# A change to a kernel

A Trainium2 kernel in raw Bass. Each change is traced through the code before it is run; then its result is given, and at the end why.

## The inputs

The reference program's inputs, by name, type and shape:

~~~text
x: float32 [32, 32, 512]
cond_128: float32 [32, 128]
fside_S_0: float32 [32]
L0_cond_weight: float32 [32, 8, 9]
L0_cond_c_weight: float32 [32, 128]
L0_ffn_gate_w: float32 [512, 8]
L0_ffn_up_w: float32 [512, 1024]
L0_ffn_down_w: float32 [1024, 512]
L0_ffn_fc1_w: float32 [512, 256]
L0_ffn_fc2_w: float32 [256, 512]
L0_ffn_expert_w: float32 [256, 256]
L0_ffn_ln_gamma: float32 [512]
L0_ffn_ln_beta: float32 [512]
L1_cond_W0: float32 [128, 128]
L1_cond_b0: float32 [128]
L1_cond_W1: float32 [128, 128]
L1_cond_b1: float32 [128]
L1_cond_W2: float32 [128, 8]
L1_cond_b2: float32 [8]
L1_cond_weight: float32 [8, 32, 32, 1]
L1_cond_bias_k: float32 [8, 32]
L1_ffn_W: float32 [512, 512]
L1_ffn_b: float32 [512]
L1_ffn_Wq: float32 [256, 512]
L1_ffn_Wk: float32 [256, 512]
L1_ffn_A: float32 [8, 16, 512]
L1_ffn_Bm: float32 [8, 512, 16]
~~~

## The kernel

This version passes the check below. Parts that the changes do not touch are left out, as marked.

~~~python
import math
from contextlib import ExitStack
import concourse.bass as bass
from concourse import mybir
F32 = mybir.dt.float32
F32R = mybir.dt.float32r
ALU = mybir.AluOpType
ACT = mybir.ActivationFunctionType
AX_X = mybir.AxisListType.X
P = 128
BANK = 512
def bass_adaln_ffn(
# ... lines 13 to 41 left out
):
    N, C, L = x.shape
    CD = cond_128.shape[1]
    INT = L0_ffn_up_w.shape[1]
    LAT = L0_ffn_fc1_w.shape[1]
    NE = L0_ffn_gate_w.shape[1]
    KT = L0_cond_weight.shape[2]
    CG = L0_cond_weight.shape[1]
    KE, CHID = L1_cond_W2.shape[1], L1_cond_W0.shape[1]
    E, R, _ = L1_ffn_A.shape
    DK = L1_ffn_Wq.shape[0] // E
    EPS = 1e-5
    SPT = P // C
    TILES = N // SPT
    HALVES = 2
    TPH = TILES // HALVES
    NPH = N // HALVES
    TOKH = TPH * P
    PH = L // P
    IC = INT // P
    LC = LAT // P
    G = C // CG
# ... lines 64 to 66 left out
    QKW = QW + HH
    NWIN = 3
    XW = P + 2
    NR = 3
# ... lines 71 to 74 left out
    with ExitStack() as ctx:
        def sb(name, shape, dt=F32, scope=ctx):
            return scope.enter_context(nc.sbuf_tensor(name, shape, dt))
        def sem(name):
            return ctx.enter_context(nc.semaphore(name))
        PS = ctx.enter_context(nc.psum_tensor("PS", [P, 8, BANK], F32))
        D = [PS[:, b, :] for b in range(4)]
        U = [PS[:, 4, :], PS[:, 5, :]]
        M = [PS[:, 6, :], PS[:, 7, :]]
        QK = [(U[0], U[1]), (M[0], M[1])]
        ident = sb("ident", [P, P])
        ones_r = sb("ones_r", [P, P], F32R)
        ones = sb("ones", [P, P])
        X = sb("X", [P, TILES, L])
        XS = sb("XS", [P, NPH, XW])
        wconv = sb("wconv", [P, NWIN, P])
        up_hi = sb("up_hi", [P, IC, PH, P], F32R)
        up_lo = sb("up_lo", [P, IC, PH, P], F32R)
        dn_hi = sb("dn_hi", [P, IC, L], F32R)
        dn_lo = sb("dn_lo", [P, IC, L], F32R)
# ... lines 95 to 97 left out
        ex_lo = sb("ex_lo", [P, LC, L], F32R)
        gate = sb("gate", [P, PH, NE])
        gate_hl = sb("gate_hl", [P, PH, P], F32R)
# ... lines 101 to 107 stand in the diff
        H_lo = sb("H_lo", [P, PH, TOKH], F32R)
        tf = sb("tf", [P, 2, PH, P])
        sbc = sb("sbc", [P, TOKH])
# ... lines 111 to 121 left out
        pr = sb("pr", [P, QW])
        hw = sb("hw", [P, P])
        hwT_hi = sb("hwT_hi", [P, 2, P], F32R)
        hwT_lo = sb("hwT_lo", [P, 2, P], F32R)
        sm = sb("sm", [P, 2, 4, E])
        with ExitStack() as early:
            def se(name, shape):
# ... lines 129 to 137 stand in the diff
            exraw = se("exraw", [P, LC, LAT])
            W0 = se("W0", [CD, CHID])
            W1 = se("W1", [CHID, CHID])
            W2 = se("W2", [CHID, KE])
            b0 = se("b0", [CHID, 1])
            b1 = se("b1", [CHID, 1])
            b2 = se("b2", [N, KE])
# ... lines 145 to 159 stand in the diff
        lat_hi = sb("lat_hi", [P, LC, TOKH], F32R)
        lat_lo = sb("lat_lo", [P, LC, TOKH], F32R)
        diag_hi, diag_lo = lat_hi[:, 0], lat_hi[:, 1]
        with ExitStack() as raw:
            up_raw = sb("up_raw", [P, PH, INT], F32, raw)
            dn_raw = sb("dn_raw", [P, IC, L], F32, raw)
            fc_raw = sb("fc_raw", [P, PH, LAT], F32, raw)
            fc2 = sb("fc2", [P, LC, L], F32, raw)
        qkT_hi = sb("qkT_hi", [P, PH, 2, QKW], F32R)
        qkT_lo = sb("qkT_lo", [P, PH, 2, QKW], F32R)
        wT_hi = sb("wT_hi", [P, PH, L], F32R)
        wT_lo = sb("wT_lo", [P, PH, L], F32R)
        bT_hi = sb("bT_hi", [P, L], F32R)
# ... lines 173 to 182 stand in the diff
        ld_fs = sem("ld_fs")
        ld_wc = sem("ld_wc")
        ld_x = [sem(f"ld_x{i}") for i in range(4)]
        ld_ex = sem("ld_ex")
        ld_fc2 = sem("ld_fc2")
        ld_up = [sem(f"ld_up{i}") for i in range(2)]
        ld_fc = sem("ld_fc")
# ... lines 190 to 195 stand in the diff
        ld_qk = sem("ld_qk")
        ld_ab = sem("ld_ab")
        s_ones = sem("s_ones")
        s_ident = sem("s_ident")
        s_zero = sem("s_zero")
# ... lines 201 to 209 stand in the diff
        s_B0p = sem("s_B0p")
        s_B0 = sem("s_B0")
        s_exTp = sem("s_exTp")
        s_exTh = sem("s_exTh")
        s_exT = sem("s_exT")
        s_fc2h = sem("s_fc2h")
# ... lines 216 to 219 left out
        s_c1p = sem("s_c1p")
        s_c1 = sem("s_c1")
        s_c2p = sem("s_c2p")
        s_c2 = sem("s_c2")
        s_lgp = sem("s_lgp")
        s_att = sem("s_att")
# ... lines 226 to 234 stand in the diff
        s_B1p = sem("s_B1p")
        s_B1 = sem("s_B1")
        s_uph = sem("s_uph")
# ... lines 238 to 245 left out
        xs_v = sem("xs_v")
        xs_a = sem("xs_a")
        s_conv = sem("s_conv")
        s_tf = sem("s_tf")
        s_Hh = sem("s_Hh")
        s_H = sem("s_H")
        s_gatez = sem("s_gatez")
        s_gateh = sem("s_gateh")
        s_gate = sem("s_gate")
# ... lines 255 to 321 left out
        def wg_turned(g):
            flat = fc_raw[:].rearrange("p a b -> p (a b)") if g < G0 else qk_raw[:].rearrange("p c a q -> p (c a q)")
# ... lines 324 to 328 left out
        def groups_after(h, c):
            if h == 0:
                return [c - PH] if c >= PH else []
            return {4: [G0], 5: [G0 + 1, G0 + 2], 6: [G0 + 3, G0 + 4], 7: [G0 + 5]}.get(c, [])
        def conv_bank(T):
            return ((U[0], U[1], D[2], D[3]), (U[0], U[1], M[0], M[1]))[T // TPH][T % TPH]
        def mix_bank(T):
            return (M[T] if T < 2 else D[T % TPH]).rearrange("p (c t) -> p c t", c=PH)
        def bcast_mid(ap, n):
            return ap.unsqueeze(1).broadcast_to([ap.shape[0], n, *ap.shape[1:]])
        def down_done(eng, i):
            h, c = divmod(i, IC)
            if c == IC - 1:
                eng.wait_ge(s_ffn, TPH * (h + 1))
# ... lines 343 to 354 stand in the diff
            dst = XS[C * j:C * (j + 1), a * SPT:b * SPT, 1:1 + P]\
                .rearrange("p (t s) m -> p t s m", s=SPT)[:, :, s]
            if eng is nc.vector:
                return nc.vector.tensor_copy(dst, src)
            return nc.scalar.activation(dst, src, ACT.Copy)
        @block.sync
        def _(sp):
            def load_x(i):
                t0, t1 = XPARTS[i]
                sp.dma_start(X[:, t0:t1, :], xt_dram[:, t0:t1, :]).then_inc(ld_x[i], 16)
            load_x(0)
# ... lines 366 to 383 stand in the diff
            for i in range(2):
                cs = slice(i * IC // 2, (i + 1) * IC // 2)
                sp.dma_start(dn_raw[:, cs, :], dnv[:, cs, :]).then_inc(ld_dn[i], 16)
            load_x(3)
            sp.dma_start(gamma[:], L0_ffn_ln_gamma.partition_broadcast(P)).then_inc(ld_gb, 16)
            sp.dma_start(rowb[:], L0_ffn_ln_beta.partition_broadcast(P)).then_inc(ld_gb, 16)
            def load_blocks(dst, w, sem_):
                wv = w.rearrange("(j c) (p a r) -> a p c j r", c=C, p=PH, r=C)
                for a in range(PH):
                    for p in range(PH):
                        sp.dma_start(dst[C * a:C * (a + 1), p].rearrange("c (j r) -> c j r", r=C), wv[a, p])\
                            .then_inc(sem_, 16)
            for i, w in enumerate((L1_ffn_Wq, L1_ffn_Wk)):
                load_blocks(qk_raw[:, :, i], w, ld_qk)
            sp.wait_ge(s_conv, TILES)
            load_blocks(w_raw, L1_ffn_W, ld_w)
            sp.wait_ge(s_H, TILES)
# ... lines 401 to 407 left out
            sp.wait_ge(s_xb, TILES)
            sp.dma_start(rowb[:], L1_ffn_b.partition_broadcast(P)).then_inc(ld_b, 16)
            for T in range(TILES):
                sp.wait_ge(s_fin, T + 1)
                sp.dma_start(out_dram[:, T, :], X[:, T, :]).then_inc(s_out, 16)
            sp.wait_ge(s_out, 16 * TILES)
        @block.gpsimd
        def _(pool):
            nc.gpsimd.memset(ident[:], 0.0).then_inc(s_ident, 1)
            nc.gpsimd.memset(wc_pad[:], 0.0).then_inc(s_zero, 1)
            pool.wait_ge(s_ident, 1)
            nc.gpsimd.affine_select(out=ident[:], in_=ident[:], compare_op=ALU.not_equal, fill=1.0, base=0,
                                    pattern=[[-1, P]], channel_multiplier=1).then_inc(s_ident, 1)
            nc.gpsimd.memset(gmask[:], 1.0).then_inc(s_gmask, 1)
            pool.wait_ge(s_gmask, 1)
            nc.gpsimd.affine_select(out=gmask[:], in_=gmask[:], compare_op=ALU.is_ge, fill=0.0, base=0,
                                    pattern=[[-CG, G]], channel_multiplier=1).then_inc(s_gmask, 1)
            pool.wait_ge(s_gmask, 2)
            nc.gpsimd.affine_select(out=gmask[:], in_=gmask[:], compare_op=ALU.is_ge, fill=0.0, base=CG - 1,
# ... lines 427 to 435 stand in the diff
            pool.wait_ge(s_fc2h, 1)
            nc.gpsimd.tensor_tensor(fc2_lo, fc2[:], fc2_hi.bitcast(F32), ALU.subtract).then_inc(s_fc2, 1)
            pool.wait_ge(s_fch, 1)
            nc.gpsimd.tensor_tensor(fc_lo[:], fc_raw[:], fc_hi[:].bitcast(F32), ALU.subtract).then_inc(s_fc, 1)
            def split_dn(c):
                pool.wait_ge(s_dnh, c + 1)
                nc.gpsimd.tensor_tensor(dn_lo[:, c, :], dn_raw[:, c, :], dn_hi[:, c, :].bitcast(F32),
                                        ALU.subtract).then_inc(s_dn, 1)
# ... lines 444 to 447 left out
            for s in range(SPT):
                if s:
                    pool.wait_ge(s_BD, s)
                nc.gpsimd.tensor_copy(BD[C * s:C * (s + 1), :, C * s:C * (s + 1)],
                                      agg.rearrange("p o (t s) -> p s t o", s=SPT)[:, s]).then_inc(s_BD, 1)
            pool.wait_ge(s_BD, SPT)
            def add_beta(T):
# ... lines 455 to 462 stand in the diff
                pool.wait_ge(s_mv, T + 1)
                if T >= TPH:
                    pool.wait_ge(s_x1, T - TPH + 1)
                nc.gpsimd.tensor_scalar(ve[:, t:t + 1], mv[:, t, 1:2], EPS, 1.0, ALU.add, ALU.mult)\
# ... lines 467 to 469 left out
            def add_bias(h):
                for t in range(TPH):
                    T = h * TPH + t
                    pool.wait_ge(s_yp, T + 1)
                    nc.gpsimd.tensor_tensor(X[:, T, :], X[:, T, :], rowb[:], ALU.add).then_inc(s_x1b, 1)
# ... lines 475 to 490 left out
            for T in range(TPH, TILES):
# ... lines 492 to 496 left out
        def _(act):
            act.dma_start(wc_nat[:], L0_cond_weight).then_inc(ld_wc, 16)
            act.dma_start(cw_nat[:], L0_cond_c_weight).then_inc(ld_c, 16)
            act.wait_ge(s_ones, 1)
# ... lines 501 to 507 stand in the diff
            def split_dn(c):
                act.wait_ge(ld_dn[c // (IC // 2)], 16)
# ... lines 510 to 517 stand in the diff
                    act.wait_ge(s_sq, i)
                nc.scalar.activation(relu[:], U[i % 2], ACT.Relu).then_inc(s_relu, 1)
            def up_split(i):
# ... lines 521 to 523 left out
                nc.scalar.activation(R_hi[i % NR], U[i % 2], ACT.Copy).then_inc(s_Rh, 1)
            def scale_rows(h):
                act.wait_ge(s_sbp, h + 1)
                nc.scalar.activation(sbc[:], M[0], ACT.Copy).then_inc(s_sb, 1)
            def diag_low(h):
                act.wait_ge(s_suml, h + 1)
                for t in range(TPH):
                    last = nc.scalar.activation(diag_lo[:, t * P:(t + 1) * P], ident[:], ACT.Copy,
                                                scale=ssum_lo[:, t:t + 1].bitcast(F32))
                last.then_inc(s_diagl, 1)
            def gate_copy(h):
# ... lines 535 to 537 left out
                nc.scalar.activation(sbc[0:2 * NE, :], M[0][0:2 * NE, :], ACT.Copy).then_inc(s_gTs, 1)
            def lat_split(n):
                act.wait_ge(s_lats, n + 1)
                if n == 0:
                    act.wait_ge(s_BD, SPT)
                nc.scalar.activation(lat_hi[:, n % LC], M[(n + 1) % LC], ACT.Copy).then_inc(s_lath, 1)
            def group_split(g):
                act.wait_ge(s_wgt, g + 1)
# ... lines 546 to 585 stand in the diff
                    nc.scalar.activation(B1[:, i * BANK:(i + 1) * BANK], D[2 + i], ACT.Copy).then_inc(s_B1, 1)
            for h in range(HALVES):
                i0 = h * IC
                if h:
                    for t in range(TPH):
                        split_H(TPH + t)
# ... lines 592 to 639 left out
            def hw_split(T):
# ... lines 641 to 643 left out
                nc.scalar.activation(hwT_hi[:, T % 2], QK[T % 2][0][:, 0:P], ACT.Copy).then_inc(s_hwh, 1)
# ... lines 645 to 658 left out
            _, b, c, d = range(TILES - 4, TILES)
# ... lines 660 to 665 left out
            hw_split(d)
        @block.vector
# ... lines 668 to 693 stand in the diff
                dve.wait_ge(s_gp, h + 1)
                parts = M[1][:, 0:TPH * 2 * NE].rearrange("p (t v e) -> p t e v", t=TPH, v=2)
                nc.vector.reduce_sum(logit[:], parts, AX_X).then_inc(s_logit, 1)
                dve.wait_ge(s_logit, h + 1)
                for t in range(TPH):
                    last = nc.vector.max(top[:, t], logit[:, t])
                last.then_inc(s_top, 1)
                dve.wait_ge(s_top, h + 1)
                nc.vector.tensor_tensor(ssum[:].unsqueeze(2), top[:, :, 0:1], top[:, :, 1:2], ALU.add)\
# ... lines 703 to 706 left out
                nc.vector.tensor_tensor(ssum_lo[:], ssum[:], ssum_hi[:].bitcast(F32), ALU.subtract).then_inc(s_suml, 1)
                for t in range(TPH):
                    last = nc.vector.tensor_scalar(diag_hi[:, t * P:(t + 1) * P], ident[:],
                                                   ssum_hi[:, t:t + 1].bitcast(F32), None, ALU.mult)
                last.then_inc(s_diag, 1)
            def up_square(i):
                dve.wait_ge(s_relu, i + 1)
                nc.vector.tensor_tensor(U[i % 2], U[i % 2], relu[:], ALU.mult).then_inc(s_sq, 1)
            def up_split(i):
                dve.wait_ge(s_Rh, i + 1)
                nc.vector.tensor_tensor(R_lo[i % NR], U[i % 2], R_hi[i % NR].bitcast(F32),
                                        ALU.subtract).then_inc(s_R, 1)
            def lat_scale(n):
# ... lines 720 to 722 left out
                nc.vector.tensor_tensor(b, b, sbc[:], ALU.mult).then_inc(s_lats, 1)
# ... lines 724 to 742 left out
            def norm_stats(T):
                dve.wait_ge(s_ffn, T + 1)
                nc.vector.bn_stats(st6[:, T % 2], D[T % TPH]).then_inc(s_bn, 1)
# ... lines 746 to 752 left out
                nc.vector.scalar_tensor_tensor(D[T % TPH], D[T % TPH], mv[:, T % TPH, 0:1], gamma[:],
                                               ALU.subtract, ALU.mult).then_inc(s_cen, 1)
            def norm_apply(T):
# ... lines 756 to 758 left out
                nc.vector.scalar_tensor_tensor(X[:, T, :], D[T % TPH], rstd[:, T % TPH:T % TPH + 1], X[:, T, :],
                                               ALU.mult, ALU.add).then_inc(s_x1, 1)
            nc.vector.memset(ones[:], 1.0).then_inc(s_ones, 1)
# ... lines 762 to 764 left out
            nc.vector.tensor_tensor(
                wc_pad[:, PH - 1:PH - 1 + KT, :].rearrange("p k (g i) -> p k g i", g=G),
# ... lines 767 to 797 stand in the diff
            dve.wait_ge(s_att, 1)
# ... lines 799 to 829 stand in the diff
                    nc.vector.transpose(agg[:, b * (C // 2):(b + 1) * (C // 2), :].rearrange("i o n -> i (o n)"),
                                        D[b][0:C, :]).then_inc(s_agg, 1)
            for h in range(HALVES):
                i0 = h * IC
                if h:
# ... lines 835 to 839 left out
                    add_ctx(TPH)
                    norm_apply(2)
                    split_H(TPH)
                    for T in range(TPH + 1, TILES):
                        add_ctx(T)
                        split_H(T)
                    norm_stats(3)
# ... lines 847 to 853 stand in the diff
                    turn_agg()
                up_square(i0 + 1)
                up_split(i0 + 1)
                if h == 0:
                    split_up(5)
                up_square(i0 + 2)
                up_split(i0 + 2)
                for n in range(LC):
                    if h == 0:
                        split_up(6 + n)
# ... lines 864 to 872 left out
            def y_bias(T):
                dve.wait_ge(s_yp, T + 1)
                b = mix_bank(T)
                nc.vector.tensor_tensor(b, b, bcast_mid(B1[:, T * P:(T + 1) * P], PH), ALU.add).then_inc(s_yb, 1)
            def y_split(T):
                hs = slice(T % TPH * P, (T % TPH + 1) * P)
                dve.wait_ge(s_Yh, T + 1)
                nc.vector.tensor_tensor(H_lo[:, :, hs], mix_bank(T), H_hi[:, :, hs].bitcast(F32),
                                        ALU.subtract).then_inc(s_Y, 1)
# ... lines 882 to 891 left out
            def weigh(T):
# ... lines 893 to 898 left out
                for a in range(2):
                    last = nc.vector.scalar_tensor_tensor(
# ... lines 901 to 955 left out
        def _(pe):
# ... lines 957 to 960 left out
            def conv(T):
                if T == TPH:
                    pe.wait_ge(s_R, IC)
# ... lines 964 to 980 stand in the diff
                last.then_inc(s_gT, 1)
# ... lines 982 to 990 stand in the diff
                last.then_inc(s_gp, 1)
            def up(i, part=None):
                h, c = divmod(i, IC)
                if h == 0:
                    pe.wait_ge(s_up, c + 1)
                if part is None:
# ... lines 997 to 1003 stand in the diff
                    last = mm3(U[i % 2][:, part], up_hi[:, c, p], up_lo[:, c, p], H_hi[:, p, part],
                               H_lo[:, p, part], p == 0, p == PH - 1)
                if part.stop == TOKH:
                    last.then_inc(s_upp, 1)
            def scale_rows(h):
                pe.wait_ge(s_diag, h + 1)
                pe.wait_ge(s_diagl, h + 1)
                nc.tensor.matmul(M[0], ones_r[:], diag_hi, start=True, stop=False)
                nc.tensor.matmul(M[0], ones_r[:], diag_lo, start=False, stop=True).then_inc(s_sbp, 1)
            def latent(n):
# ... lines 1014 to 1020 left out
                for p in range(PH):
                    last = mm3(M[(n + 1) % LC], fc_hi[:, p, c * P:(c + 1) * P], fc_lo[:, p, c * P:(c + 1) * P],
                               H_hi[:, p], H_lo[:, p], p == 0, p == PH - 1)
                last.then_inc(s_latp, 1)
            def down(i):
# ... lines 1026 to 1029 left out
                for t in range(TPH):
# ... lines 1031 to 1037 left out
                    last = mm3(D[t], R_hi[i % NR][:, ts], R_lo[i % NR][:, ts], dn_hi[:, c], dn_lo[:, c],
# ... lines 1039 to 1049 left out
            def mix(T):
# ... lines 1051 to 1059 left out
                for p in range(PH):
                    last = nc.tensor.matmul(mix_bank(T)[:, p, :], X[:, T, p * P:(p + 1) * P], BD[:, T],
                                            start=True, stop=True)
                last.then_inc(s_yp, 1)
            def qk(T):
# ... lines 1065 to 1070 left out
                for a in range(2):
                    for p in range(PH):
                        last = mm3(QK[T % 2][a][:, 0:QKW], H_hi[:, p, ts], H_lo[:, p, ts],
                                   qkT_hi[:, p, a], qkT_lo[:, p, a], p == 0, p == PH - 1)
                last.then_inc(s_qkp, 1)
# ... lines 1076 to 1081 left out
            def turn_hw(T):
                pe.wait_ge(s_hw, T + 1)
                nc.tensor.transpose(QK[T % 2][0][:, 0:P], hw[:], ident[:]).then_inc(s_hwp, 1)
            def combine(T):
                pe.wait_ge(s_hwT, T + 1)
                mm3(D[T % TPH], hwT_hi[:, T % 2], hwT_lo[:, T % 2], bT_hi[:], bT_lo[:], False, True)\
                    .then_inc(s_res, 1)
            def turn_expert():
                pe.wait_ge(ld_ex, 16)
                for mc in range(LC):
                    for lc in range(LC):
# ... lines 1093 to 1098 stand in the diff
                for p in range(PH):
                    k0 = PH - 1 + PH * a - p
                    last = nc.tensor.transpose(M[1][:, a * P + p * C:a * P + (p + 1) * C],
                                               wc_pad[:, k0:k0 + PH, :].rearrange("p k c -> p (k c)"),
                                               ident[0:C, 0:C])
            last.then_inc(s_wcT, 1)
# ... lines 1105 to 1135 stand in the diff
                    last = mm3(D[lc], exT_hi[:, mc, ms], exT_lo[:, mc, ms], fc2_hi[:, mc], fc2_lo[:, mc],
                               mc == 0, mc == LC - 1)
                last.then_inc(s_E2p, 1)
# ... lines 1139 to 1167 stand in the diff
                    up(i, slice(0, TOKH // 2))
                if h == 0:
                    turn_att()
                up(h * IC, slice(TOKH // 2, TOKH))
# ... lines 1172 to 1174 left out
                up(h * IC + 1, slice(TOKH // 2, TOKH))
# ... lines 1176 to 1240 left out
~~~

## The check

Each version is built for the chip and then run in the instruction-level simulator with its race detector on. The run must end, and the outputs must be finite and agree with the reference within bounds. A version can fail by a data race, a semaphore race, a deadlock, NaN or inf, wrong values, a read of memory that it has not written, or a refusal by the build. The simulator fills memory that was never written with NaN and refuses most reads of bytes that still belong to an earlier tile.

## Change 1, to the kernel above

~~~diff
--- before.py
+++ after.py
@@ -101,7 +101,7 @@
         logit = sb("logit", [P, TPH, NE])
         gamma = sb("gamma", [P, L])
         rowb = sb("rowb", [P, L])
-        B0 = sb("B0", [P, N * C])
+        B0 = sb("B0", [P, TOKH])
         B1 = sb("B1", [P, N * C])
         BD = sb("BD", [P, TILES, P])
         H_hi = sb("H_hi", [P, PH, TOKH], F32R)
@@ -129,9 +129,13 @@
                 return sb(name, shape, F32, early)
             c_nat = se("c_nat", [N, CD])
             cw_nat = se("cw_nat", [C, CD])
-            cT = se("cT", [CD, N])
+            cT = se("cT", [CD, 2, N])
+            turn2 = se("turn2", [2 * N, N])
+            rows = se("rows", [2 * N, C])
+            rows_hl = sb("rows_hl", [2 * N, C], F32R, early)
+            aggb_hl = sb("aggb_hl", [2 * N, C], F32R, early)
             cwT = se("cwT", [CD, C])
-            fsb = se("fsb", [P, C])
+            fsb = se("fsb", [2 * N, C])
             wc_nat = se("wc_nat", [C, CG, KT])
             wc_pad = se("wc_pad", [C, NWIN * PH + PH - 1, C])
             gmask = se("gmask", [C, G])
@@ -145,15 +149,16 @@
             h1 = se("h1", [CHID, N])
             h2 = se("h2", [CHID, N])
             att = se("att", [N, 4, KE])
-            attT = se("attT", [KE, N])
+            att3 = se("att3", [N, 3, 32])
+            attT3 = sb("attT3", [96, N], F32R, early)
+            attT2 = se("attT2", [KE, 2, N])
             bk = se("bk", [KE, C])
         relu = sb("relu", [P, TOKH])
         ring = sb("ring", [P, NR - 1, 2, TOKH], F32R)
         with ExitStack() as later:
-            wk = sb("wk", [KE, C, C], F32, later)
-            prod1 = sb("prod1", [KE, N, C], F32, later)
-            prod0 = sb("prod0", [CD, N, C], F32, later)
-            agg = prod0[0:C]
+            wk = sb("wk", [96, C, C], F32, later)
+            wk3 = sb("wk3", [96, C, C], F32R, later)
+            agg = sb("agg", [C, N, C], F32, later)
         ring_last = sb("ring_last", [P, 2, TOKH], F32R)
         R_hi = [ring[:, 0, 0], ring[:, 1, 0], ring_last[:, 0]]
         R_lo = [ring[:, 0, 1], ring[:, 1, 1], ring_last[:, 1]]
@@ -173,10 +178,9 @@
         bT_lo = sb("bT_lo", [P, L], F32R)
         w_raw = XS[:].rearrange("p n w -> p (n w)")[:, 0:PH * L].rearrange("p (c l) -> p c l", c=PH)
         tflat = tf[:].rearrange("p a b c -> p (a b c)")
+        fold = up_hi[0:2 * N, IC - 2:IC].rearrange("k c p q -> k (c p q)").rearrange("k (n o) -> k n o", o=C)
         a_raw = tflat[:, 0:L].rearrange("p (c q) -> p c q", c=PH)
         b_raw = tflat[:, L:2 * L]
-        prod0_hi, prod0_lo = (t[:, 0:2, :].rearrange("p a b -> p (a b)") for t in (H_hi, H_lo))
-        prod1_hi, prod1_lo = (dn_lo[0:KE, i:i + 2, :].rearrange("p a b -> p (a b)") for i in (4, 6))
         fc2_hi, fc2_lo = dn_lo[:, 4:6, :], dn_lo[:, 6:8, :]
         exT_hi, exT_lo = (t.rearrange("p (c m) -> p c m", c=LC) for t in (ex_lo[:, 0, :], ex_lo[:, 1, :]))
         ld_c = sem("ld_c")
@@ -190,6 +194,7 @@
         ld_gate = sem("ld_gate")
         ld_dn = [sem(f"ld_dn{i}") for i in range(2)]
         ld_cond = sem("ld_cond")
+        ld_wk = sem("ld_wk")
         ld_gb = sem("ld_gb")
         ld_b = sem("ld_b")
         ld_w = sem("ld_w")
@@ -201,9 +206,17 @@
         s_gmask = sem("s_gmask")
         s_cTp = sem("s_cTp")
         s_cT = sem("s_cT")
-        s_prod0 = sem("s_prod0")
-        s_prod0h = sem("s_prod0h")
-        s_prod0s = sem("s_prod0s")
+        s_turn2 = sem("s_turn2")
+        s_ctxp = sem("s_ctxp")
+        s_ctx = sem("s_ctx")
+        s_rows = sem("s_rows")
+        s_att3 = sem("s_att3")
+        s_wkz = sem("s_wkz")
+        s_wkh = sem("s_wkh")
+        s_wk = sem("s_wk")
+        s_aggbp = sem("s_aggbp")
+        s_aggb = sem("s_aggb")
+        s_rowsb = sem("s_rowsb")
         s_wcp = sem("s_wcp")
         s_wcT = sem("s_wcT")
         s_wconv = sem("s_wconv")
@@ -226,9 +239,7 @@
         s_aexp = sem("s_aexp")
         s_aTp = sem("s_aTp")
         s_aT = sem("s_aT")
-        s_prod1 = sem("s_prod1")
-        s_prod1h = sem("s_prod1h")
-        s_prod1s = sem("s_prod1s")
+        s_aTl = sem("s_aTl")
         s_AGp = sem("s_AGp")
         s_agg = sem("s_agg")
         s_BD = sem("s_BD")
@@ -343,12 +354,13 @@
             else:
                 eng.wait_ge(s_down, h * (IC - 1) + c + 1)
         XPARTS = [(0, 1), (1, 2), (2, TPH), (TPH, TILES)]
-        def phase_copies(eng, t0, t1):
-            for s in range(SPT):
-                for j in range(PH):
-                    if (PH * s + j < 10) == (eng is nc.vector):
-                        last = phase_copy(eng, s, j, t0, t1)
-            return last
+        XV = [10, 10, 8, 10]
+        def xs_ready(T, s):
+            if T < 2:
+                return {0: [(xs_v, 2 * T + 1)], 2: [(xs_v, 2 * T + 2), (xs_a, T + 1)]}.get(s, [])
+            if T == 2:
+                return [[(xs_v, 5)], [(xs_v, 6)], [(xs_a, 3)], [(xs_a, 4)]][s]
+            return [(xs_v, 7), (xs_a, 5)] if T == TPH and s == 0 else []
         def phase_copy(eng, s, j, t0, t1):
             src = X[C * s:C * (s + 1), t0:t1, :].rearrange("p t (m j) -> p t m j", j=PH)[:, :, :, j]
             a, b = t0 % TPH, (t1 - 1) % TPH + 1
@@ -366,18 +378,21 @@
             sp.dma_start(c_nat[:], cond_128).then_inc(ld_c, 16)
             load_x(1)
             load_x(2)
-            sp.dma_start(fsb[:], fside_S_0.partition_broadcast(P)).then_inc(ld_fs, 16)
+            sp.dma_start(fsb[:], fside_S_0.partition_broadcast(2 * N)).then_inc(ld_fs, 16)
             sp.dma_start(exraw[:], L0_ffn_expert_w.rearrange("(c p) m -> p c m", p=P)).then_inc(ld_ex, 16)
+            sp.dma_start(fc2[:], L0_ffn_fc2_w.rearrange("(c p) l -> p c l", p=P)).then_inc(ld_fc2, 16)
+            sp.dma_start(gate[:], L0_ffn_gate_w.rearrange("(m p) e -> m p e", p=PH)).then_inc(ld_gate, 16)
+            upv = L0_ffn_up_w.rearrange("(m p) i -> m p i", p=PH)
+            sp.dma_start(up_raw[:, :, 0:INT // 2], upv[:, :, 0:INT // 2]).then_inc(ld_up[0], 16)
             for dst, src in ((W0, L1_cond_W0), (W1, L1_cond_W1), (W2, L1_cond_W2), (bk, L1_cond_bias_k)):
                 sp.dma_start(dst[:], src).then_inc(ld_cond, 16)
             for dst, src in ((b0, L1_cond_b0), (b1, L1_cond_b1)):
                 sp.dma_start(dst[:], src.rearrange("(p a) -> p a", a=1)).then_inc(ld_cond, 16)
             sp.dma_start(b2[:], L1_cond_b2.partition_broadcast(N)).then_inc(ld_cond, 16)
-            sp.dma_start(wk[:], L1_cond_weight.rearrange("k o i a -> k o (i a)")).then_inc(ld_cond, 16)
-            sp.dma_start(fc2[:], L0_ffn_fc2_w.rearrange("(c p) l -> p c l", p=P)).then_inc(ld_fc2, 16)
-            sp.dma_start(gate[:], L0_ffn_gate_w.rearrange("(m p) e -> m p e", p=PH)).then_inc(ld_gate, 16)
-            upv = L0_ffn_up_w.rearrange("(m p) i -> m p i", p=PH)
-            sp.dma_start(up_raw[:, :, 0:INT // 2], upv[:, :, 0:INT // 2]).then_inc(ld_up[0], 16)
+            sp.wait_ge(s_wkz, 1)
+            for b in range(3):
+                sp.dma_start(wk[32 * b:32 * b + KE], L1_cond_weight.rearrange("k o i a -> k o (i a)"))\
+                    .then_inc(ld_wk, 16)
             sp.dma_start(fc_raw[:], L0_ffn_fc1_w.rearrange("(m p) i -> m p i", p=PH)).then_inc(ld_fc, 16)
             sp.dma_start(up_raw[:, :, INT // 2:INT], upv[:, :, INT // 2:INT]).then_inc(ld_up[1], 16)
             dnv = L0_ffn_down_w.rearrange("(c p) l -> p c l", p=P)
@@ -427,9 +442,15 @@
                                     pattern=[[CG, G]], channel_multiplier=-1).then_inc(s_gmask, 1)
             nc.gpsimd.memset(XS[:, :, 0:1], 0.0)
             nc.gpsimd.memset(XS[:, :, XW - 1:XW], 0.0).then_inc(s_zero, 1)
-            pool.wait_ge(s_cT, 1)
-            nc.gpsimd.tensor_tensor(prod0[:], bcast_mid(cwT[:], N), cT[:].unsqueeze(2).broadcast_to([CD, N, C]),
-                                    ALU.mult).then_inc(s_prod0, 1)
+            nc.gpsimd.memset(turn2[:], 0.0).then_inc(s_turn2, 1)
+            nc.gpsimd.memset(att3[:], 0.0).then_inc(s_att3, 1)
+            pool.wait_ge(s_turn2, 1)
+            nc.gpsimd.affine_select(out=turn2[:], in_=turn2[:], compare_op=ALU.not_equal, fill=1.0, base=0,
+                                    pattern=[[-1, N]], channel_multiplier=1).then_inc(s_turn2, 1)
+            pool.wait_ge(s_turn2, 2)
+            nc.gpsimd.affine_select(out=turn2[:], in_=turn2[:], compare_op=ALU.not_equal, fill=1.0, base=-N,
+                                    pattern=[[-1, N]], channel_multiplier=1).then_inc(s_turn2, 1)
+            nc.gpsimd.memset(wk[:], 0.0).then_inc(s_wkz, 1)
             nc.gpsimd.memset(nhalf[:], -0.5)
             nc.gpsimd.memset(gate_hl[:].bitcast(mybir.dt.uint32), 0).then_inc(s_gatez, 1)
             nc.gpsimd.memset(BD[:], 0.0).then_inc(s_zero, 1)
@@ -455,8 +476,8 @@
                 if T == 0:
                     pool.wait_ge(ld_gb, 32)
                 if T % TPH == 0:
-                    pool.wait_ge(xs_v, 3 + T // TPH)
-                    pool.wait_ge(xs_a, 3 + T // TPH)
+                    pool.wait_ge(xs_v, 6 + T // TPH)
+                    pool.wait_ge(xs_a, 4 + T // TPH)
                 nc.gpsimd.tensor_tensor(X[:, T, :], X[:, T, :], rowb[:], ALU.add).then_inc(s_xb, 1)
             def norm_scale(T):
                 t = T % TPH
@@ -501,7 +522,16 @@
             nc.scalar.activation(ones_r[:], ones[:], ACT.Copy).then_inc(s_ones, 1)
             def shift_copies(i):
                 act.wait_ge(ld_x[i], 16)
-                phase_copies(nc.scalar, *XPARTS[i]).then_inc(xs_a, 1)
+                for q in range(XV[i], SPT * PH):
+                    s, j = divmod(q, PH)
+                    last = phase_copy(nc.scalar, s, j, *XPARTS[i])
+                    if i == 0 and q == 13:
+                        act.wait_ge(s_wcT, 1)
+                        nc.scalar.activation(wconv[:].rearrange("p a q -> p (a q)"), M[1][:, 0:NWIN * P], ACT.Copy)\
+                            .then_inc(s_wconv, 1)
+                    if i == 2 and q == 11:
+                        last.then_inc(xs_a, 1)
+                last.then_inc(xs_a, 1)
             def split_up(c):
                 act.wait_ge(ld_up[c // (IC // 2)], 16)
                 nc.scalar.activation(up_hi[:, c], up_raw[:, :, c * P:(c + 1) * P], ACT.Copy).then_inc(s_uph, 1)
@@ -510,8 +540,15 @@
                 nc.scalar.activation(dn_hi[:, c, :], dn_raw[:, c, :], ACT.Copy).then_inc(s_dnh, 1)
             def split_H(T):
                 t = T % TPH
-                act.wait_ge(s_tf, T + 1)
-                nc.scalar.activation(H_hi[:, :, t * P:(t + 1) * P], tf[:, T % 2], ACT.Copy).then_inc(s_Hh, 1)
+                hs = slice(t * P, (t + 1) * P)
+                if T < TPH:
+                    act.wait_ge(s_conv, T + 1)
+                    nc.scalar.activation(H_hi[:, :, hs].rearrange("m p (n o) -> m p n o", o=C),
+                                         conv_bank(T).rearrange("m (n p o) -> m p n o", n=SPT, p=PH),
+                                         ACT.Copy).then_inc(s_Hh, 1)
+                    return
+                act.wait_ge(s_tf, T - TPH + 1)
+                nc.scalar.activation(H_hi[:, :, hs], tf[:, T % 2], ACT.Copy).then_inc(s_Hh, 1)
             def up_relu(i):
                 act.wait_ge(s_upp, i + 1)
                 if i:
@@ -546,40 +583,41 @@
                 nc.scalar.activation(wg_dst(g, True), wg_turned(g), ACT.Copy).then_inc(s_wgh, 1)
             for i in range(3):
                 shift_copies(i)
-            act.wait_ge(s_prod0, 1)
-            nc.scalar.activation(prod0_hi, prod0[:].rearrange("d n o -> d (n o)"), ACT.Copy).then_inc(s_prod0h, 1)
+            act.wait_ge(ld_fc2, 16)
+            nc.scalar.activation(fc2_hi, fc2[:], ACT.Copy).then_inc(s_fc2h, 1)
             act.wait_ge(s_exTp, 1)
             nc.scalar.activation(exT_hi.rearrange("p c m -> p (c m)"), M[1], ACT.Copy).then_inc(s_exTh, 1)
-            act.wait_ge(ld_fc2, 16)
-            nc.scalar.activation(fc2_hi, fc2[:], ACT.Copy).then_inc(s_fc2h, 1)
-            act.wait_ge(ld_cond, 16 * 8)
+            split_H(0)
+            split_up(0)
+            act.wait_ge(ld_cond, 16 * 7)
             act.wait_ge(s_c1p, 1)
             nc.scalar.activation(h1[:], M[0][:, 0:N], ACT.Gelu, bias=b0[:, 0:1]).then_inc(s_c1, 1)
-            split_H(0)
-            split_up(0)
+            split_H(1)
+            split_H(2)
+            split_up(1)
             act.wait_ge(s_c2p, 1)
             nc.scalar.activation(h2[:], M[0][:, 0:N], ACT.Gelu, bias=b1[:, 0:1]).then_inc(s_c2, 1)
-            split_H(1)
-            split_up(1)
-            split_H(2)
+            split_H(3)
+            act.wait_ge(ld_wk, 48)
+            nc.scalar.activation(wk3[:], wk[:], ACT.Copy).then_inc(s_wkh, 1)
             act.wait_ge(s_att, 3)
             nc.scalar.activation(att[:, 2, :], att[:, 1, :], ACT.Exp, accum_out=att[:, 3, 0:1]).then_inc(s_aexp, 1)
-            split_H(3)
+            act.wait_ge(ld_gate, 16)
+            act.wait_ge(s_gatez, 1)
+            nc.scalar.activation(gate_hl[:, :, 0:NE], gate[:], ACT.Copy).then_inc(s_gateh, 1)
             for i in range(LC):
                 act.wait_ge(s_E2p, i + 1)
                 nc.scalar.activation(ex_hi[:, i, :], D[i], ACT.Copy).then_inc(s_E2h, 1)
+            act.wait_ge(s_B0p, 1)
+            nc.scalar.activation(B0[:], M[1], ACT.Copy).then_inc(s_B0, 1)
             act.wait_ge(s_aTp, 1)
-            nc.scalar.activation(attT[:], M[0][0:KE, 0:N], ACT.Copy).then_inc(s_aT, 1)
-            act.wait_ge(ld_gate, 16)
-            act.wait_ge(s_gatez, 1)
-            nc.scalar.activation(gate_hl[:, :, 0:NE], gate[:], ACT.Copy).then_inc(s_gateh, 1)
+            nc.scalar.activation(attT3[:], M[0][0:96, 0:N], ACT.Copy).then_inc(s_aT, 1)
+            nc.scalar.activation(attT2[:], bcast_mid(M[0][0:KE, 0:N], 2), ACT.Copy).then_inc(s_aT, 1)
             act.wait_ge(ld_fc, 16)
             nc.scalar.activation(fc_hi[:], fc_raw[:], ACT.Copy).then_inc(s_fch, 1)
             split_up(2)
             split_up(3)
             split_up(4)
-            act.wait_ge(s_prod1, 1)
-            nc.scalar.activation(prod1_hi, prod1[:].rearrange("k n o -> k (n o)"), ACT.Copy).then_inc(s_prod1h, 1)
             def make_B1():
                 for i in range(2):
                     act.wait_ge(s_B1p, i + 1)
@@ -668,26 +706,37 @@
         def _(dve):
             def shift_copies(i):
                 dve.wait_ge(ld_x[i], 16)
-                phase_copies(nc.vector, *XPARTS[i]).then_inc(xs_v, 1)
+                for q in range(XV[i]):
+                    s, j = divmod(q, PH)
+                    last = phase_copy(nc.vector, s, j, *XPARTS[i])
+                    if (i < 2 and q == 7) or (i == 2 and q == 3):
+                        last.then_inc(xs_v, 1)
+                last.then_inc(xs_v, 1)
             def split_up(c):
                 dve.wait_ge(s_uph, c + 1)
                 nc.vector.tensor_tensor(up_lo[:, c], up_raw[:, :, c * P:(c + 1) * P], up_hi[:, c].bitcast(F32),
                                         ALU.subtract).then_inc(s_up, 1)
             def add_ctx(T):
                 dve.wait_ge(s_conv, T + 1)
-                if T == 0:
-                    dve.wait_ge(s_B0, 2)
-                if T >= 2:
+                if T == TPH:
+                    dve.wait_ge(s_B0, 1)
+                if T >= TPH + 2:
                     dve.wait_ge(s_H, T - 1)
                 nc.vector.tensor_tensor(
                     tf[:, T % 2].rearrange("m p (n o) -> m n p o", o=C),
                     conv_bank(T).rearrange("m (n p o) -> m n p o", n=SPT, p=PH),
-                    B0[:, T * P:(T + 1) * P].rearrange("m (n o) -> m n o", o=C).unsqueeze(2)
+                    B0[:, (T - TPH) * P:(T - TPH + 1) * P].rearrange("m (n o) -> m n o", o=C).unsqueeze(2)
                     .broadcast_to([P, SPT, PH, C]), ALU.add).then_inc(s_tf, 1)
             def split_H(T):
                 t = T % TPH
                 dve.wait_ge(s_Hh, T + 1)
                 hs = slice(t * P, (t + 1) * P)
+                if T < TPH:
+                    nc.vector.tensor_tensor(H_lo[:, :, hs].rearrange("m p (n o) -> m p n o", o=C),
+                                            conv_bank(T).rearrange("m (n p o) -> m p n o", n=SPT, p=PH),
+                                            H_hi[:, :, hs].bitcast(F32).rearrange("m p (n o) -> m p n o", o=C),
+                                            ALU.subtract).then_inc(s_H, 1)
+                    return
                 nc.vector.tensor_tensor(H_lo[:, :, hs], tf[:, T % 2], H_hi[:, :, hs].bitcast(F32),
                                         ALU.subtract).then_inc(s_H, 1)
             def gate_sum(h):
@@ -767,31 +816,32 @@
                 wc_nat[:].rearrange("p i k -> p k i").unsqueeze(2).broadcast_to([C, KT, G, CG]),
                 gmask[:].unsqueeze(1).unsqueeze(3).broadcast_to([C, KT, G, CG]), ALU.mult).then_inc(s_wcp, 1)
             shift_copies(0)
-            dve.wait_ge(s_wcT, 1)
-            nc.vector.tensor_copy(wconv[:].rearrange("p a q -> p (a q)"), M[1][:, 0:NWIN * P]).then_inc(s_wconv, 1)
             dve.wait_ge(s_cTp, 1)
-            nc.vector.tensor_copy(cT[:], M[0][:, 0:N])
+            nc.vector.tensor_copy(cT[:], bcast_mid(M[0][:, 0:N], 2))
             nc.vector.tensor_copy(cwT[:], M[0][:, N:N + C]).then_inc(s_cT, 1)
             shift_copies(1)
             shift_copies(2)
-            dve.wait_ge(s_prod0h, 1)
-            nc.vector.tensor_tensor(prod0_lo, prod0[:].rearrange("d n o -> d (n o)"), prod0_hi.bitcast(F32),
-                                    ALU.subtract).then_inc(s_prod0s, 1)
+            def fold_rows(hl):
+                return nc.vector.tensor_tensor(fold, bcast_mid(hl[:].bitcast(F32), N),
+                                               turn2[:].unsqueeze(2).broadcast_to([2 * N, N, C]), ALU.mult)
+            dve.wait_ge(ld_fs, 16)
+            dve.wait_ge(s_ctxp, 1)
+            nc.vector.tensor_tensor(rows[:], M[0][0:2 * N, 64:64 + C], fsb[:], ALU.add).then_inc(s_ctx, 1)
+            dve.wait_ge(s_ctx, 1)
+            nc.vector.tensor_copy(rows_hl[:], rows[:]).then_inc(s_ctx, 1)
+            dve.wait_ge(s_ctx, 2)
+            nc.vector.tensor_tensor(rows_hl[N:2 * N], rows[N:2 * N], rows_hl[N:2 * N].bitcast(F32),
+                                    ALU.subtract).then_inc(s_ctx, 1)
+            dve.wait_ge(s_ctx, 3)
+            dve.wait_ge(s_turn2, 3)
+            fold_rows(rows_hl).then_inc(s_rows, 1)
             dve.wait_ge(s_exTh, 1)
             nc.vector.tensor_tensor(exT_lo.rearrange("p c m -> p (c m)"), M[1],
                                     exT_hi.rearrange("p c m -> p (c m)").bitcast(F32), ALU.subtract).then_inc(s_exT, 1)
-            dve.wait_ge(ld_fs, 16)
-            for i in range(2):
-                dve.wait_ge(s_B0p, i + 1)
-                nc.vector.tensor_tensor(B0[:, i * BANK:(i + 1) * BANK].rearrange("p (n o) -> p n o", o=C),
-                                        D[i].rearrange("p (n o) -> p n o", o=C), bcast_mid(fsb[:], BANK // C),
-                                        ALU.add).then_inc(s_B0, 1)
-            add_ctx(0)
-            add_ctx(1)
             split_H(0)
             split_up(0)
-            add_ctx(2)
             split_H(1)
+            split_H(2)
             split_up(1)
             dve.wait_ge(s_lgp, 1)
             nc.vector.tensor_tensor(att[:, 0, :], M[0][0:N, 0:KE], b2[:], ALU.add).then_inc(s_att, 1)
@@ -799,31 +849,38 @@
             nc.vector.reduce_max(att[:, 3, 1:2], att[:, 0, :], AX_X).then_inc(s_att, 1)
             dve.wait_ge(s_att, 2)
             nc.vector.tensor_scalar(att[:, 1, :], att[:, 0, :], att[:, 3, 1:2], None, ALU.subtract).then_inc(s_att, 1)
-            add_ctx(3)
-            split_H(2)
+            split_H(3)
+            dve.wait_ge(s_wkh, 1)
+            nc.vector.tensor_tensor(wk3[32:64], wk[32:64], wk3[32:64].bitcast(F32), ALU.subtract).then_inc(s_wk, 1)
             dve.wait_ge(s_aexp, 1)
             nc.vector.reciprocal(att[:, 3, 2:3], att[:, 3, 0:1]).then_inc(s_att, 1)
             dve.wait_ge(s_att, 4)
-            nc.vector.tensor_scalar(att[:, 0, :], att[:, 2, :], att[:, 3, 2:3], None, ALU.mult).then_inc(s_att, 1)
-            split_H(3)
+            dve.wait_ge(s_att3, 1)
+            nc.vector.tensor_scalar(att3[:, :, 0:KE], bcast_mid(att[:, 2, :], 3), att[:, 3, 2:3], None, ALU.mult)\
+                .then_inc(s_att, 1)
+            dve.wait_ge(s_gateh, 1)
+            nc.vector.tensor_tensor(gate_hl[:, :, NE:2 * NE], gate[:], gate_hl[:, :, 0:NE].bitcast(F32),
+                                    ALU.subtract).then_inc(s_gate, 1)
             dve.wait_ge(s_E2p, LC)
             for i in range(LC):
                 dve.wait_ge(s_E2h, i + 1)
                 nc.vector.tensor_tensor(ex_lo[:, i, :], D[i], ex_hi[:, i, :].bitcast(F32),
                                         ALU.subtract).then_inc(s_E2, 1)
-            dve.wait_ge(s_gateh, 1)
-            nc.vector.tensor_tensor(gate_hl[:, :, NE:2 * NE], gate[:], gate_hl[:, :, 0:NE].bitcast(F32),
-                                    ALU.subtract).then_inc(s_gate, 1)
             dve.wait_ge(s_aT, 1)
-            nc.vector.tensor_tensor(prod1[:], bcast_mid(bk[:], N), attT[:].unsqueeze(2).broadcast_to([KE, N, C]),
-                                    ALU.mult).then_inc(s_prod1, 1)
+            nc.vector.tensor_tensor(attT3[64:96], M[0][64:96, 0:N], attT3[64:96].bitcast(F32),
+                                    ALU.subtract).then_inc(s_aTl, 1)
             split_up(2)
             split_up(3)
             split_up(4)
-            def split_prod1():
-                dve.wait_ge(s_prod1h, 1)
-                nc.vector.tensor_tensor(prod1_lo, prod1[:].rearrange("k n o -> k (n o)"), prod1_hi.bitcast(F32),
-                                        ALU.subtract).then_inc(s_prod1s, 1)
+            def fold_aggb():
+                dve.wait_ge(s_aggbp, 1)
+                nc.vector.tensor_copy(aggb_hl[:], D[2][0:2 * N, 0:C]).then_inc(s_aggb, 1)
+                dve.wait_ge(s_aggb, 1)
+                nc.vector.tensor_tensor(aggb_hl[N:2 * N], D[2][N:2 * N, 0:C], aggb_hl[N:2 * N].bitcast(F32),
+                                        ALU.subtract).then_inc(s_aggb, 1)
+                dve.wait_ge(s_aggb, 2)
+                dve.wait_ge(s_B0p, 1)
+                fold_rows(aggb_hl).then_inc(s_rowsb, 1)
             def turn_agg():
                 dve.wait_ge(s_AGp, 1)
                 for b in range(2):
@@ -847,7 +904,7 @@
                     norm_apply(3)
                 up_square(i0)
                 if h == 0:
-                    split_prod1()
+                    fold_aggb()
                 up_split(i0)
                 gate_sum(h)
                 if h == 0:
@@ -964,17 +1021,29 @@
                 if T == TPH + 2:
                     pe.wait_ge(s_lat, LC)
                 for s in range(SPT):
+                    for sem_, n in xs_ready(T, s):
+                        pe.wait_ge(sem_, n)
                     for a in range(NWIN):
                         last = nc.tensor.matmul(conv_bank(T)[:, s * P:(s + 1) * P],
                                                 XS[:, T % TPH * SPT + s, a:a + P], wconv[:, a],
-                                                start=(a == 0), stop=(a == NWIN - 1))
-                last.then_inc(s_conv, 1)
+                                                start=(a == 0 and (T >= TPH or s == 0)),
+                                                stop=(T >= TPH and a == NWIN - 1))
+                if T >= TPH:
+                    last.then_inc(s_conv, 1)
+            def conv_bias(T):
+                if T == 0:
+                    pe.wait_ge(s_ones, 2)
+                    pe.wait_ge(s_rows, 1)
+                nc.tensor.matmul(conv_bank(T).rearrange("m (n p o) -> m n p o", n=SPT, p=PH), ones_r[0:2 * N, :],
+                                 fold[:, T * SPT:(T + 1) * SPT, :].unsqueeze(2).broadcast_to([2 * N, SPT, PH, C]),
+                                 start=False, stop=True).then_inc(s_conv, 1)
             def gate_rows(h):
                 if h == 0:
                     pe.wait_ge(s_gate, 1)
-                    pe.wait_ge(s_aT, 1)
+                    pe.wait_ge(s_aT, 2)
+                    pe.wait_ge(s_aTl, 1)
                 else:
-                    pe.wait_ge(s_tf, TPH + 3)
+                    pe.wait_ge(s_tf, 3)
                 for p in range(PH):
                     nc.tensor.matmul(M[0], gate_hl[:, p], H_hi[:, p], start=(p == 0), stop=False)
                     last = nc.tensor.matmul(M[0], gate_hl[:, p], H_lo[:, p], start=False, stop=(p == PH - 1))
@@ -982,9 +1051,9 @@
             def gate_logits(h):
                 pe.wait_ge(s_gTs, h + 1)
                 if h == 0:
-                    pe.wait_ge(s_exT, 1)
+                    pe.wait_ge(s_B0, 1)
                 else:
-                    pe.wait_ge(s_tf, TILES)
+                    pe.wait_ge(s_tf, TPH)
                 for t in range(TPH):
                     last = nc.tensor.transpose(M[1][:, t * 2 * NE:(t + 1) * 2 * NE],
                                                sbc[0:2 * NE, t * P:(t + 1) * P], ident[0:2 * NE, 0:2 * NE])
@@ -997,7 +1066,8 @@
                     part = slice(0, TOKH)
                 if c < 2:
                     pe.wait_ge(s_H, TPH * h + part.stop // P)
-                    pe.wait_ge(s_tf, TPH * h + c + 1)
+                    if h:
+                        pe.wait_ge(s_tf, c + 1)
                 if i >= 2:
                     pe.wait_ge(s_R, i - 1)
                 for p in range(PH):
@@ -1093,6 +1163,11 @@
                         last = nc.tensor.transpose(M[1][:, mc * LAT + lc * P:mc * LAT + (lc + 1) * P],
                                                    exraw[:, lc, mc * P:(mc + 1) * P], ident[:])
                 last.then_inc(s_exTp, 1)
+            def warm(n):
+                for _ in range(n):
+                    nc.tensor.matmul(D[0][:, 0:P], ones[:], ones[:], start=True, stop=True)
+            pe.wait_ge(s_ones, 1)
+            warm(7)
             pe.wait_ge(s_ident, 2)
             pe.wait_ge(s_wcp, 1)
             for a in range(NWIN):
@@ -1105,31 +1180,26 @@
             pe.wait_ge(ld_c, 32)
             nc.tensor.transpose(M[0][:, 0:N], c_nat[:], ident[0:N, 0:N])
             nc.tensor.transpose(M[0][:, N:N + C], cw_nat[:], ident[0:C, 0:C]).then_inc(s_cTp, 1)
+            warm(2)
             pe.wait_ge(s_wconv, 1)
             pe.wait_ge(s_zero, 2)
-            for t in range(2):
-                pe.wait_ge(xs_v, t + 1)
-                pe.wait_ge(xs_a, t + 1)
-                conv(t)
+            conv(0)
+            pe.wait_ge(s_cT, 1)
+            nc.tensor.matmul(M[0][0:2 * N, 64:64 + C], cT[:].rearrange("d a n -> d (a n)"), cwT[:],
+                             start=True, stop=True).then_inc(s_ctxp, 1)
+            conv(1)
             turn_expert()
-            pe.wait_ge(s_ones, 2)
-            pe.wait_ge(s_prod0s, 1)
-            for i in range(2):
-                bs = slice(i * BANK, (i + 1) * BANK)
-                nc.tensor.matmul(D[i], ones_r[:], prod0_hi[:, bs], start=True, stop=False)
-                nc.tensor.matmul(D[i], ones_r[:], prod0_lo[:, bs], start=False, stop=True).then_inc(s_B0p, 1)
-            pe.wait_ge(ld_cond, 16 * 8)
-            pe.wait_ge(s_cT, 1)
-            nc.tensor.matmul(M[0][:, 0:N], W0[:], cT[:], start=True, stop=True).then_inc(s_c1p, 1)
-            pe.wait_ge(xs_v, 3)
-            pe.wait_ge(xs_a, 3)
+            pe.wait_ge(ld_cond, 16 * 7)
+            nc.tensor.matmul(M[0][:, 0:N], W0[:], cT[:, 0], start=True, stop=True).then_inc(s_c1p, 1)
             conv(2)
+            for t in range(3):
+                conv_bias(t)
             conv(3)
+            conv_bias(3)
             pe.wait_ge(s_c1, 1)
             nc.tensor.matmul(M[0][:, 0:N], W1[:], h1[:], start=True, stop=True).then_inc(s_c2p, 1)
             pe.wait_ge(s_exT, 1)
             pe.wait_ge(s_fc2, 1)
-            pe.wait_ge(s_B0, 2)
             for lc in range(LC):
                 for mc in range(LC):
                     ms = slice(lc * P, (lc + 1) * P)
@@ -1139,29 +1209,32 @@
                 if lc == 0:
                     pe.wait_ge(s_c2, 1)
                     nc.tensor.matmul(M[0][0:N, 0:KE], h2[:], W2[:], start=True, stop=True).then_inc(s_lgp, 1)
+            nc.tensor.matmul(M[1], ones_r[0:2 * N, :], fold[:, N // 2:N, :].rearrange("k n o -> k (n o)"),
+                             start=True, stop=True).then_inc(s_B0p, 1)
             def turn_att():
                 pe.wait_ge(s_att, 5)
-                nc.tensor.transpose(M[0][0:KE, 0:N], att[:, 0, :], ident[0:N, 0:N]).then_inc(s_aTp, 1)
+                nc.tensor.transpose(M[0][0:96, 0:N], att3[:].rearrange("n b k -> n (b k)"), ident[0:N, 0:N])\
+                    .then_inc(s_aTp, 1)
             def mixing():
-                pe.wait_ge(s_aT, 1)
+                pe.wait_ge(s_aT, 2)
+                pe.wait_ge(s_aTl, 1)
+                pe.wait_ge(s_wk, 1)
                 pe.wait_ge(s_E2, LC)
-                wf = wk[:].rearrange("k o i -> k (o i)")
+                wf = wk3[:].rearrange("k o i -> k (o i)")
+                nc.tensor.matmul(D[2][0:2 * N, 0:C], attT2[:].rearrange("k a n -> k (a n)"), bk[:],
+                                 start=True, stop=True).then_inc(s_aggbp, 1)
                 for b in range(2):
-                    last = nc.tensor.matmul(D[b][0:N, :], attT[:], wf[:, b * BANK:(b + 1) * BANK],
+                    last = nc.tensor.matmul(D[b][0:N, :], attT3[:], wf[:, b * BANK:(b + 1) * BANK],
                                             start=True, stop=True)
                 last.then_inc(s_AGp, 1)
             def mixing_bias():
-                pe.wait_ge(s_prod1s, 1)
-                pe.wait_ge(s_tf, TPH)
+                pe.wait_ge(s_rowsb, 1)
+                flat = fold.rearrange("k n o -> k (n o)")
                 for i in range(2):
-                    bs = slice(i * BANK, (i + 1) * BANK)
-                    nc.tensor.matmul(D[2 + i], ones_r[0:KE, :], prod1_hi[:, bs], start=True, stop=False)
-                    nc.tensor.matmul(D[2 + i], ones_r[0:KE, :], prod1_lo[:, bs], start=False, stop=True)\
-                        .then_inc(s_B1p, 1)
+                    nc.tensor.matmul(D[2 + i], ones_r[0:2 * N, :], flat[:, i * BANK:(i + 1) * BANK],
+                                     start=True, stop=True).then_inc(s_B1p, 1)
             for h in range(HALVES):
                 if h:
-                    pe.wait_ge(xs_v, 4)
-                    pe.wait_ge(xs_a, 4)
                     for t in range(TPH):
                         conv(TPH + t)
                 for i in (h * IC, h * IC + 1):
~~~

### Trace

1. Hunks in order.
   - B0 shrinks to [P, TOKH].
   - Early scope: cT gains a dimension; turn2, rows, rows_hl, aggb_hl, att3, attT3 and attT2 are added, and attT goes.
   - Later scope: wk [96,C,C], wk3 and agg; prod0 and prod1 go.
   - `fold` is a view of up_hi chunks IC-2 and IC-1.
   - Semaphores are swapped: s_turn2, s_ctx, s_rows, s_wk*, s_aggb*, s_rowsb, s_aTl.
   - phase_copies becomes XV with xs_ready.
   - SP: the loads are reordered, and wk is loaded three times behind s_wkz.
   - Pool: memsets and selects for turn2, att3 and wk; the xs_v/xs_a thresholds change.
   - ACT: wconv evacuation, split_H from PSUM, fc2 order, wk3, B0, attT3 and attT2.
   - DVE: rows, fold_rows, fold_aggb, add_ctx only for T >= TPH.
   - PE: conv accumulation without start, conv_bias, ctx matmul, warm, mixing, mixing_bias.

2. Sizes. Two BANK pieces covered N*C, so N*C = 1024. PH*s+j ran over 16, and the 96-row blocks are of 32. With C = 32: SPT 4, N 32, TILES 8, TPH 4, TOKH 512, PH 4, 2N = 64. IC = 8, LC = 2. `fold` is 64 rows of 2*4*128 = 1024 elements, that is 32x32. The shape fits.

3. Shift counts. xs_v: parts 0 and 1 give two each (1..4), part 2 gives 5 and 6, part 3 gives 7. xs_a: 1, 2, then 3 (at q == 11) and 4, then 5. For T=0, s=0 needs v>=1 (q 0..7 cover s=0,1); s=2 needs v>=2 and a>=1. For part 2, DVE does q 0..7 and ACT 8..15: v5 after s=0, v6 after s=1, a3 after s=2, a4 after s=3. T=4 needs v7 and a5. Pool needs 6 and 4 for h=0, then 7 and 5. All match.

4. Early DMA counts. ld_cond now has 4+2+1 = 7 transfers, and the waits use 16*7. ld_wk has three, waited at 48. SP waits for s_wkz from Pool, whose preceding instructions wait only on Pool's own s_ident, s_gmask and s_turn2. No cycle appears here.

5. Is accumulation without start at s>0 sound? conv for T<TPH has start only at s=0, a=0. The Trainium skill on PSUM says the first_mm matmul clears the bits of the whole 2 KiB bank over the quadrants written. The other column groups therefore overwrite first, and later windows add. conv_bias adds over all 512 columns with start=False. It waits for s_rows and is the only incrementer of s_conv for T<TPH. ACT and DVE then read in the chain s_conv, s_Hh, s_H.

6. Splits. rows_hl holds the rounded copy in rows 0..63, then rows 32..63 become the remainder, and turn2 has ones at k=n and k=n+32. ones_r^T times fold therefore gives hi+lo. turn2 is written by Pool: memset (1), select (2), select (3), and DVE waits for s_turn2 >= 3. attT3 blocks are hi, hi, lo; wk3 blocks are hi, lo, hi. Three products result, as intended. Unused rows come from zeroed att3 and wk.

7. B0. M[1] receives fold[:, 16:32], 512 columns, ahead of s_B0p. ACT copies it and raises s_B0 to 1. gate_logits(0) waits for s_B0 before reusing M[1], and add_ctx(TPH) waits for it too. fold is rewritten by fold_rows(aggb_hl), which waits for s_B0p >= 1. That PE completion covers the earlier conv_bias reads, since matmuls finish in program order.

8. Does the later scope keep its overlap? It was 3*4096 bytes and is again 3*4096. ring_last lies over wk, lat_hi over wk3, lat_lo over agg. diag_hi is lat_hi[:, 0], written in gate_sum after s_gp; mixing reads wk3 on PE. The position of mixing against gate_logits is in lines left out. This cannot be decided here.

9. The early scope closes before `relu = sb("relu", [P, TOKH])`, which stands one indentation level out, so relu and ring start at the base of the early bytes. Which early tensors lie in relu's 2048 bytes? With CD = 128:
   - c_nat 0-512, cw_nat 512-1024, cT 1024-1280
   - turn2 1280-1408, rows 1408-1536, rows_hl 1536-1664
   - aggb_hl 1664-1792, cwT 1792-1920, fsb 1920-2048

   Both turn2 and aggb_hl lie inside relu. A smaller CD only moves them lower.

10. Who reads turn2 last? fold_rows multiplies by `turn2[:].unsqueeze(2)`. Its second call, fold_rows(aggb_hl), is in fold_aggb, called after `up_square(i0)`. up_square(0) waits for s_relu >= 1, incremented by ACT's `nc.scalar.activation(relu[:], U[i % 2], ACT.Relu)`. That write covers all 128 partitions and columns 0..511. Columns 320..351 of rows 0..63 are exactly turn2. On every schedule relu(0) is written before the second fold. No printed line rewrites turn2 after Pool's early selects, and fold_aggb waits for nothing that restores it.

11. Consequence. fold becomes aggb_hl times relu values of the first up block instead of the doubled identity. mixing_bias sums that over 64 rows into D[2] and D[3]; ACT copies to B1 through make_B1; y_bias adds B1 to every tile. On a chip the result stays finite. For nonzero bk the bias term is wrong in all samples. The first use, for rows_hl, runs long before relu(0) and is sound.

12. Is there also a race? aggb_hl is written after up_square(0). up_relu(1) waits only for s_upp >= 2 and s_sq >= 1, and the latter is already met at that point. Unless ACT passes `diag_low(0)` first (its s_suml comes from gate_sum, behind fold_aggb on DVE), relu(1) overlaps those accesses. ACT's order is in lines 592 to 639, left out. A race is therefore possible, while the corruption of step 10 needs no timing.

13. Does ring hurt the others? attT3, attT2 and bk sit beyond 6144 bytes, in ring slot 1. up_split(1) comes after turn_agg, which waits for s_AGp, so the mixing reads are over. The early total stays near 8.8 KB, under relu plus ring at 10240, for modest CG*KT.

14. The second user of fold: up_hi chunks 6 and 7 are refilled by ACT's split_up(6) and (7), whose place is left out. Undecided.

15. Weighing. The certain fault is turn2 overwritten by relu(0) before fold_aggb reads it, which on a chip makes B1 wrong and finite. A race between relu(1) and fold_aggb is the close alternative, resting on unseen order. The forecast is wrong values.

Verdict before the run: it gives wrong values (chance of passing: 8 in 100).

### Result

The version failed with a data race.

~~~text
PsumBankConflict: PSUM bank conflict (core 0): PE WRITE(PS) and the earlier DVE READ(PS) both use PSUM bank 6, partitions 0-31, and nothing orders them: the earlier instruction is DVE instruction #33 and engine PE is only synchronized with DVE instructions through #24.
Prior Instruction I-696 : DVE TensorTensor wait:S[s_ctxp]>=1 out=[dt.float32@rows_set:[[32, 64], [1, 32]]] in=[dt.float32@PS_set+3136:[[4096, 64], [1, 32]], dt.float32@fsb_set:[[32, 64], [1, 32]]] op=AluOpType.add  update:S[s_ctx]++1
Current Instruction I-1267 :  PE Matmult wait:S[ld_cond]>=112 out=[dt.float32@PS_set+3072:[[4096, 128], [1, 32]]] in=[dt.float32@cT_set:[[64, 128], [1, 32]], dt.float32@W0_set:[[128, 128], [1, 128]]] start_tensor_calc=True stop_tensor_calc=True tile_size=(128, 128) tile_position=(0, 0)  update:S[s_c1p]++1
~~~

## Trying a fix

DVE's `rows` add reads `M[0][0:2 * N, 64:64 + C]` (offset 3136 = 6*512 + 64). PE's `W0` matmul writes `M[0][:, 0:N]` (3072 = 6*512), also in bank 6. Its `ld_cond` wait of 112 = 16*7 orders nothing against that add, so the added ctx product on `M[0]` set this off. PE must wait for the add's own `s_ctx`, count 1, just before this write; the other printed reuses of `M[0]` and `M[1]` wait for their readers. Steps 9 and 10 name a second fault: the message's row lengths confirm N = C = 32 and CD = 128, so `turn2` and `aggb_hl` lie under `relu`. They must outlive `relu` and ring slot 0, so both go behind `bk`, into slot 1.

~~~diff
--- before.py
+++ after.py
@@ -131,8 +131,6 @@
             cw_nat = se("cw_nat", [C, CD])
             cT = se("cT", [CD, 2, N])
-            turn2 = se("turn2", [2 * N, N])
             rows = se("rows", [2 * N, C])
             rows_hl = sb("rows_hl", [2 * N, C], F32R, early)
-            aggb_hl = sb("aggb_hl", [2 * N, C], F32R, early)
             cwT = se("cwT", [CD, C])
             fsb = se("fsb", [2 * N, C])
@@ -154,4 +152,6 @@
             attT2 = se("attT2", [KE, 2, N])
             bk = se("bk", [KE, C])
+            turn2 = se("turn2", [2 * N, N])
+            aggb_hl = sb("aggb_hl", [2 * N, C], F32R, early)
         relu = sb("relu", [P, TOKH])
         ring = sb("ring", [P, NR - 1, 2, TOKH], F32R)
@@ -1191,4 +1191,5 @@
             turn_expert()
             pe.wait_ge(ld_cond, 16 * 7)
+            pe.wait_ge(s_ctx, 1)
             nc.tensor.matmul(M[0][:, 0:N], W0[:], cT[:, 0], start=True, stop=True).then_inc(s_c1p, 1)
             conv(2)
~~~

The wait puts the `W0` write behind DVE's read, and the DVE work before that add needs nothing later from PE, so no cycle arises. The move keeps the early total unchanged, and slot 1 is likely written only after `up_square(1)`, which follows `fold_aggb` on DVE. Left-out order remains the risk: `split_up(6)` against `mixing_bias` on `fold`, and `mixing` against `diag_hi` over `wk3`. A pass is more likely than not. Chance of passing: 72 in 100.

The patched version passed the check.

The run confirms that the wait and the move together satisfy the check; the patched version was not run on a chip. The `s_ctx` wait cures the conflict, but holds PE ahead of `conv(2)`, which could come first with the wait behind it. No run tested the wait alone or the move alone. "row lengths confirm" is false for CD: the partition counts of `cT_set` and `W0_set` give 128. The forecast's slot 1 order rests partly on left-out lines. So does the sentence on the other reuses of `M[0]` and `M[1]`: `latent`, `mix` and `qk` write these banks too, and the start of each, where such waits would stand, is left out.

## Why change 1 failed

The Trainium skill's PSUM page counts conflicts by bank and 32-partition quadrant, so disjoint columns do not separate two engines. Before change 1, DVE's reads of `M[0]` ahead of the W0 matmul ended at the `s_cT` increment, for which PE waited. On a chip the harm comes when the two overlap: the page measures that pairing as `PSUM_COLLISION`, and colliding readers mostly get wrong data.

The trace in hindsight. Step 3 checked the xs counts and step 5 followed `s_rows` into `conv_bias`, but no step asked who last reads `M[0]` after `.then_inc(s_ctxp, 1)`. Even `xs_v` at 6 would not order that read, because DVE issues `shift_copies(2)` before the rows add.

Steps 9 to 11 name a fault in the layout that the printed code supports. No run showed it by itself: the conflict stopped the first run, and the patched version moves `turn2` and `aggb_hl` away from `relu`. Step 15 ranked that fault first without checking earlier PSUM reuse.

To carry over. When a change adds an engine's access to a PSUM bank, read or write, find the accesses by other engines to the same bank and 32-partition quadrants before and after it. Something must order each pair, such as a wait on the earlier access's completion or on a later one that implies it, even if the columns are disjoint.
